# A change to a kernel

A Trainium2 kernel in Tile for eight cores. Each change is traced through the code before it is run; then its result is given, and at the end why.

## The inputs

From the reference program:

~~~python
kernel_name = 'mk_adaln_ffn_d1_seqx_r8_eb8bde'
~~~

The reference program's inputs, by name, type and shape, before any split over the cores:

~~~text
x: bfloat16 [128, 32, 256]
cond_2048: bfloat16 [128, 256]
L0_cond_W_ih: bfloat16 [256, 768]
L0_cond_W_hh: bfloat16 [256, 768]
L0_cond_b_ih: bfloat16 [768]
L0_cond_b_hh: bfloat16 [768]
L0_ffn_w_gate_up: bfloat16 [2048, 256]
L0_ffn_w_proj: bfloat16 [256, 1024]
~~~

## The kernel

This version passes the check below.

~~~python
import concourse.bass as bass
import concourse.tile as tile
from concourse import mybir
F32 = mybir.dt.float32
BF = mybir.dt.bfloat16
ACTF = mybir.ActivationFunctionType
ALU = mybir.AluOpType
ET = mybir.EngineType
B, T, D, H = 16, 32, 256, 1024
EPS = 1.1920928955078125e-07
CORES = ("core_a", "core_b", "hbm")
def input_shard_spec():
    return {
        "x": (CORES, None, None),
        "cond_2048": (CORES, None),
        "L0_ffn_w_gate_up": (CORES, None),
        "L0_ffn_w_proj": (None, CORES),
    }
def kernel(tc, ins, outs):
    nc = tc.nc
    x, cond = ins["x"], ins["cond_2048"]
    w_ih, w_hh = ins["L0_cond_W_ih"], ins["L0_cond_W_hh"]
    b_ih, b_hh = ins["L0_cond_b_ih"], ins["L0_cond_b_hh"]
    w_gu, w_pj = ins["L0_ffn_w_gate_up"], ins["L0_ffn_w_proj"]
    out = outs[0]
    group = [list(range(8))]
    with (
        tc.sbuf_pool(name="const", bufs=1) as cp,
        tc.sbuf_pool(name="work", bufs=4) as wp,
        tc.psum_pool(name="ring", bufs=1) as rp,
        tc.psum_pool(name="psum", bufs=4) as pp,
    ):
        ident = cp.tile([128, 128], BF, name="ident")
        xt = [cp.tile([128, 256], BF, name=f"xt{c}") for c in range(4)]
        wih = cp.tile([128, 2, 768], BF, name="wih")
        whh_rz = cp.tile([128, 2, 512], BF, name="whh_rz")
        whh_n = cp.tile([128, 2, 256], BF, name="whh_n")
        whv = cp.tile([128, 2, 2, 256], BF, name="whv")
        ct = cp.tile([B, 256], BF, name="ct")
        bias = cp.tile([128, 128], BF, name="bias")
        wn = cp.tile([128, 12, 64], BF, name="wn")
        x2 = cp.tile([128, 2, T * B], BF, name="x2")
        x4 = cp.tile([128, 2, T * B], BF, name="x4")
        hT = cp.tile([128, 2, T * B], BF, name="hT")
        h0 = cp.tile([128, 2, B], BF, name="h0")
        H0 = cp.tile([128, 2, B], BF, name="H0")
        ws_gu = cp.tile([128, 512], BF, name="ws_gu")
        ws_pj = cp.tile([128, 256], BF, name="ws_pj")
        ev_gu = cp.tile([128, 8, 512], BF, name="ev_gu")
        ev_pj = cp.tile([128, 8, 256], BF, name="ev_pj")
        eye2 = cp.tile([128, 12], BF, name="eye2")
        selRZ = cp.tile([128, 2, 2, B], BF, name="selRZ")
        selN = cp.tile([128, 2, B, 2], BF, name="selN")
        tRZ = cp.tile([128, 2, 2, B], F32, name="tRZ")
        tN = cp.tile([128, 2, B, 2], F32, name="tN")
        tr = [cp.tile([128, 2, B, 2], F32, name=f"tr{i}") for i in range(2)]
        ones = cp.tile([128, 1], BF, name="ones")
        mhalf = cp.tile([128, 1], F32, name="mhalf")
        warm = cp.tile([128, 8], F32, name="warm")
        pieces = [(4 * i, 4, 4) for i in range(7)] + [(28, 2, 4), (30, 2, 4)]
        groups = [(0, 8), (8, 8), (16, 8), (24, 6), (30, 2)]
        recv = [cp.tile([128, n, 256], BF, name=f"recv{i}") for i, (_, n) in enumerate(groups)]
        xtail = {}
        Rb = rp.tile([128, 16, 2, B], F32, name="Rb")
        Zb = rp.tile([128, 16, 2, B], F32, name="Zb")
        Nb = [rp.tile([128, 8, 2, B, 2], F32, name=f"Nb{i}") for i in range(2)]
        nc.vector.memset(bias[:], 0.0)
        def xsrc(t0, n):
            return x[:, t0 : t0 + n, :].rearrange("b t d -> t b d")
        def wsrc(w, lo, hi):
            return w[:, lo:hi].rearrange("(k p) n -> p k n", p=128)
        nc.sync.dma_start(out=wih[:], in_=wsrc(w_ih, 0, 768))
        nc.scalar.dma_start(out=ct[:], in_=cond[:, :])
        nc.gpsimd.dma_start(out=bias[6:12, :], in_=b_hh[:].rearrange("(m p) -> m p", p=128))
        nc.sync.dma_start(out=xt[0][:], in_=xsrc(0, 8))
        nc.scalar.dma_start(out=bias[0:6, :], in_=b_ih[:].rearrange("(m p) -> m p", p=128))
        nc.sync.dma_start(out=whh_rz[:], in_=wsrc(w_hh, 0, 512))
        nc.scalar.dma_start(out=whh_n[:], in_=wsrc(w_hh, 512, 768))
        nc.sync.dma_start(
            out=wn[:, 0:8, :].rearrange("p (a g) e -> p a (g e)", a=2),
            in_=w_gu[:, :].rearrange("(a p) d -> p a d", p=128),
        )
        nc.sync.dma_start(
            out=wn[:, 8:12, :].rearrange("p (a g) e -> p a (g e)", a=2),
            in_=w_pj[:, :].rearrange("(a p) h -> p a h", p=128),
        )
        for c in range(1, 4):
            nc.sync.dma_start(out=xt[c][:], in_=xsrc(8 * c, 8))
        for i, (t0, n) in enumerate(groups):
            if n == 8:
                xtail[i] = xt[t0 // 8]
            else:
                xtail[i] = cp.tile([n * B, 256], BF, name=f"xtail{i}")
                nc.sync.dma_start(out=xtail[i][:], in_=xsrc(t0, n))
        nc.vector.memset(warm[:], 0.0)
        nc.vector.memset(ident[:], 0.0)
        nc.vector.memset(eye2[:], 0.0)
        nc.scalar.activation(out=warm[:], in_=warm[:], func=ACTF.Silu)
        nc.gpsimd.affine_select(
            out=ident[:], in_=ident[:], compare_op=ALU.not_equal, fill=1.0,
            base=0, pattern=[[-1, 128]], channel_multiplier=1,
        )
        nc.gpsimd.affine_select(
            out=eye2[:], in_=eye2[:], compare_op=ALU.not_equal, fill=2.0,
            base=0, pattern=[[-1, 12]], channel_multiplier=1,
        )
        nc.vector.memset(ones[:], 1.0 / H)
        nc.vector.memset(mhalf[:], -0.5)
        for i in range(2):
            nc.vector.memset(tr[i][:], 0.0)
        def rows(lo, n):
            return eye2[:, lo : lo + n].unsqueeze(2).to_broadcast([128, n, B])
        nc.vector.tensor_tensor(out=selRZ[:].rearrange("p g m b -> p (g m) b"), in0=rows(0, 4), in1=rows(6, 4), op=ALU.add)
        nc.vector.tensor_copy(out=selN[:, :, :, 0], in_=rows(10, 2))
        nc.vector.scalar_tensor_tensor(out=selN[:, :, :, 1], in0=rows(4, 2), scalar=2.0, in1=rows(10, 2),
                                       op0=ALU.mult, op1=ALU.add)
        with (
            tc.collective(
                replica_groups=group,
                shared_outs=[ev_gu[:], ev_pj[:]] + [r[:] for r in recv],
                sems=2 + len(groups),
            ) as cc,
            tc.manual_schedule(engines={ET.PE, ET.Activation, ET.DVE, ET.Pool}),
        ):
            def mm(o, lhsT, rhs, start=False):
                nc.tensor.matmul(o, lhsT=lhsT, rhs=rhs, start=start, stop=False, skip_group_check=True)
            pe_q, act_q, dve_q, pool_q = [], [], [], []
            gi_q = {None: [], 0: [], 1: []}
            def x_transpose(c):
                p = pp.tile([128, 2, 128], BF, name="g")
                for k in range(2):
                    nc.tensor.transpose(p[:, k, :], xt[c][:, k * 128 : (k + 1) * 128], ident[:])
                return p
            def gi(g, t0, n, par=None, start=False):
                ts = slice(t0 * B, (t0 + n) * B)
                q = t0 % 16
                items = []
                for m in range(2):
                    for k in range(2):
                        def one(m=m, k=k):
                            w = wih[:, k, g * 256 + m * 128 : g * 256 + m * 128 + 128]
                            st = start and m == 0 and k == 0
                            if g == 2:
                                src = x4[:, k, ts].rearrange("p (t s b) -> p t s b", s=2, b=B)[:, :, par, :]
                                mm(Nb[par][:, q // 2 : (q + n) // 2, m, :, 1], w, src, start=st)
                            else:
                                src = x2[:, k, ts].rearrange("p (t b) -> p t b", b=B)
                                mm((Rb if g == 0 else Zb)[:, q : q + n, m, :], w, src, start=st)
                        items.append((max(32, n * B // (2 if g == 2 else 1)), one))
                return items
            def bias_mm(g, t0, n, par=None):
                q = t0 % 16
                if g == 2:
                    mm(Nb[par][:, q // 2 : (q + n) // 2].rearrange("p t m b s -> p t (m b s)"), bias[:],
                       selN[:].rearrange("p m b s -> p (m b s)").unsqueeze(1).to_broadcast([128, n // 2, 64]))
                else:
                    mm((Rb if g == 0 else Zb)[:, q : q + n].rearrange("p t m b -> p t (m b)"), bias[:],
                       selRZ[:, g].rearrange("p m b -> p (m b)").unsqueeze(1).to_broadcast([128, n, 32]))
            def refill(g, t0, n, par=None):
                q = t0 % 16
                if g == 2:
                    o = Nb[par][:, q // 2 : (q + n) // 2].rearrange("p t m b s -> p t (m b s)")
                    i = tN[:].rearrange("p m b s -> p (m b s)").unsqueeze(1).to_broadcast([128, n // 2, 64])
                else:
                    o = (Rb if g == 0 else Zb)[:, q : q + n].rearrange("p t m b -> p t (m b)")
                    i = tRZ[:, g].rearrange("p m b -> p (m b)").unsqueeze(1).to_broadcast([128, n, 32])
                nc.scalar.copy(o, i)
            def wb(g, half, m, k):
                ms = slice(m * 128, m * 128 + 128)
                if half:
                    return whv[:, k, 0 if g == 0 else 1, ms]
                if g == 2:
                    return whh_n[:, k, ms]
                return whh_rz[:, k, g * 256 + m * 128 : g * 256 + m * 128 + 128]
            def hr(t, half, v):
                for m in range(2):
                    for k in range(2):
                        mm(Rb[:, t % 16, m, :], wb(0, half, m, k), v[:, k, :])
            def hn(t, half, v):
                for m in range(2):
                    for k in range(2):
                        mm(Nb[t % 2][:, (t % 16) // 2, m, :, :], wb(2, half, m, k),
                           v[:, k, :].unsqueeze(2).to_broadcast([128, B, 2]))
            def hz(t, v):
                for m in range(2):
                    for k in range(2):
                        mm(Zb[:, t % 16, m, :], wb(1, False, m, k), v[:, k, :])
            hm = [cp.tile([128, 8, n * B], BF, name=f"hm{i}") for i, (_, n) in enumerate(groups)]
            sq = [cp.tile([128, 8, n * B], BF, name=f"sq{i}") for i, (_, n) in enumerate(groups)]
            todo = [8 * n for _, n in groups]
            live = [0]
            def unit(i, j0):
                t0, n, nj = pieces[i]
                nt = n * B
                gr = [q for q, (g0, gn) in enumerate(groups) if g0 <= t0 < g0 + gn][0]
                off = (t0 - groups[gr][0]) * B
                st = {}
                def pe(a):
                    if a == 0:
                        st["g"] = pp.tile([128, 2, nj, nt], F32, name="g")
                    j = j0 + a
                    for s in range(2):
                        for k in range(2):
                            o = k * 256 + (j % 2) * 128
                            mm(st["g"][:, s, a, :], ev_gu[:, 4 * s + j // 2, o : o + 128], hT[:, k, t0 * B : t0 * B + nt],
                               start=a == 0 and s == 0 and k == 0)
                    if a == nj - 1:
                        act_q.append((60 + nj * nt * 0.84, b))
                def b():
                    sl = wp.tile([128, nj, nt], BF, name="sl")
                    nc.scalar.activation(out=sl[:], in_=st["g"][:, 0], func=ACTF.Silu, scale=0.5)
                    hj = hm[gr][:, j0 : j0 + nj, off : off + nt]
                    def c():
                        nc.vector.tensor_mul(hj, sl[:], st["g"][:, 1])
                        live[0] -= 1
                        if gr == len(groups) - 1:
                            for j in range(j0, j0 + nj):
                                pe_q.append((300, lambda j=j: proj_last(j), j == 0))
                        else:
                            act_q.append((310, d))
                    def d():
                        nc.scalar.activation(out=sq[gr][:, j0 : j0 + nj, off : off + nt], in_=hj, func=ACTF.Square)
                        todo[gr] -= nj * n
                        if todo[gr] == 0:
                            pe_q[0:0] = [(288, lambda j=j: proj(gr, j), j == 0) for j in range(8)]
                    dve_q.append((70 + nj * nt * 1.04, c))
                return [(4 * max(32, nt), lambda a=a: pe(a), a == 0) for a in range(nj)]
            po = {}
            def proj(i, j):
                t0, n = groups[i]
                nt = n * B
                if j == 0:
                    po[i] = pp.tile([128, 257], F32, name="g")
                    for jj in range(8):
                        mm(po[i][:nt, 256:257], sq[i][:, jj, :], ones[:], start=jj == 0)
                p = po[i]
                mm(p[:nt, 0:256], hm[i][:, j, :], ev_pj[:, j, :])
                if j == 0:
                    ms = wp.tile([128, 1], F32, name="ms")
                    inv = wp.tile([128, 1], F32, name="inv")
                    ot = wp.tile([128, 256], BF, name="ot")
                    st = {"f": f"{i}"}
                    def e():
                        nc.vector.tensor_scalar_add(ms[:nt], p[:nt, 256:257], 4 * EPS)
                        pool_q.append(lambda: nc.gpsimd.tensor_tensor(
                            out=inv[:nt], in0=ms[:nt], in1=mhalf[:nt], op=ALU.pow))
                    po[i, "v"] = (inv, ot)
                    dve_q.insert(0, (75, e))
                if j == 7:
                    inv, ot = po[i, "v"]
                    def f(h):
                        cs = slice(128 * h, 128 * h + 128)
                        nc.vector.scalar_tensor_tensor(out=ot[:nt, cs], in0=p[:nt, cs], scalar=inv[:nt],
                                                       in1=xtail[i][:nt, cs], op0=ALU.mult, op1=ALU.add)
                        if h:
                            live[0] -= 1
                            pool_q.append(lambda: send(i, ot))
                    dve_q.append((260, lambda: f(0)))
                    dve_q.append((260, lambda: f(1)))
            def proj_last(j):
                i = len(groups) - 1
                nt = groups[i][1] * B
                if j == 0:
                    po["p"] = pp.tile([128, 256], F32, name="g")
                    po["q"] = pp.tile([128, nt], F32, name="g")
                p, q = po["p"], po["q"]
                mm(q[:nt, :], hm[i][:, j, :], hm[i][:, j, :], start=j == 0)
                if j % 4 == 3:
                    for jj in range(j - 3, j + 1):
                        mm(p[:nt, :], hm[i][:, jj, :], ev_pj[:, jj, :], start=jj == 0)
                if j == 7:
                    dg = wp.tile([128, nt], F32, name="dg")
                    ms = wp.tile([128, 1], F32, name="ms")
                    inv = wp.tile([128, 1], F32, name="inv")
                    ot = wp.tile([128, 256], BF, name="ot")
                    nc.vector.tensor_tensor_reduce(out=dg[:nt], in0=q[:nt, :], in1=ident[:nt, :nt], scale=1.0 / H,
                                                   scalar=4 * EPS, op0=ALU.mult, op1=ALU.add, accum_out=ms[:nt])
                    nc.gpsimd.tensor_tensor(out=inv[:nt], in0=ms[:nt], in1=mhalf[:nt], op=ALU.pow)
                    nc.vector.scalar_tensor_tensor(out=ot[:nt], in0=p[:nt, :], scalar=inv[:nt], in1=xtail[i][:nt],
                                                   op0=ALU.mult, op1=ALU.add)
                    pool_q.append(lambda: send(i, ot))
            def send(i, ot):
                t0, n = groups[i]
                nt = n * B
                cc.remote_dma_broadcast_einops(recv[i][:], ot[:nt], remote_sem=cc.sems[2 + i],
                                               repeat="R (t b) f -> S (R b) t f", sizes={"t": n, "b": B})
                cc.wait_inc(cc.sems[2 + i], 16, acquire=[recv[i][:]])
                nc.sync.dma_start(out=out[:, t0 : t0 + n, :], in_=recv[i][:])
            def run_pe(budget):
                while pe_q and budget > 0:
                    cost, f, need = pe_q[0]
                    if need and live[0] >= 4:
                        break
                    pe_q.pop(0)
                    live[0] += need
                    f()
                    budget -= cost
            def flush(q, budget=None):
                while q:
                    if budget is not None:
                        if q[0][0] > budget:
                            break
                        budget -= q[0][0]
                        q.pop(0)[1]()
                    else:
                        q.pop(0)()
            asum = cp.tile([128, 12], F32, name="asum")
            sc = cp.tile([128, 12], BF, name="scl")
            hf = cp.tile([128, 12], F32, name="hf")
            sg = cp.tile([128, 12, 64], BF, name="sg")
            aw = cp.tile([128, 12, 64], BF, name="aw")
            m1 = cp.tile([128, 12, 64], BF, name="m1")
            wq = cp.tile([128, 12, 64], BF, name="wq")
            qwork, qdone = [], []
            for part, lo, hi in ((0, 0, 4), (1, 4, 6)):
                qwork += [("red", i) for i in range(lo, hi)] + [("scales", part)]
                qwork += [("cmp", i) for i in range(lo, hi)] + [("mul", i) for i in range(lo, hi)]
            qcost = {"red": 133, "scales": 80, "cmp": 133, "mul": 67}
            def bc(v, q):
                return v[:, q].unsqueeze(2).to_broadcast([128, q.stop - q.start, 64])
            def qsign(q):
                nc.scalar.activation(out=sg[:, q], in_=wn[:, q], func=ACTF.Sign)
            def qabs(q):
                nc.scalar.activation(out=aw[:, q], in_=wn[:, q], func=ACTF.Abs)
            def quant(budget):
                while qwork and budget >= 66 + qcost[qwork[0][0]]:
                    kind, i0 = qwork.pop(0)
                    cost, i1 = 66 + qcost[kind], i0 + 1
                    while qwork and qwork[0][0] == kind and cost + qcost[kind] <= budget:
                        i1 = qwork.pop(0)[1] + 1
                        cost += qcost[kind]
                    budget -= cost
                    q = slice(2 * i0, 2 * i1)
                    if kind == "red":
                        nc.vector.tensor_reduce(out=asum[:, q], in_=wn[:, q], axis=mybir.AxisListType.X, op=ALU.add,
                                                apply_absolute_value=True)
                    elif kind == "scales":
                        q = slice(0, 8) if i0 == 0 else slice(8, 12)
                        nc.vector.tensor_scalar(out=sc[:, q], in0=asum[:, q], scalar1=1.0 / 64, scalar2=1e-8, op0=ALU.mult, op1=ALU.max)
                        nc.vector.tensor_scalar_mul(hf[:, q], sc[:, q], 0.5)
                        for p in range(q.start, q.stop, 4):
                            p = slice(p, p + 4)
                            nc.gpsimd.tensor_tensor(out=sg[:, p], in0=sg[:, p], in1=bc(sc, p), op=ALU.mult)
                    elif kind == "cmp":
                        nc.vector.tensor_tensor(out=m1[:, q], in0=aw[:, q], in1=bc(hf, q), op=ALU.is_gt)
                    else:
                        nc.vector.tensor_mul(wq[:, q], m1[:, q], sg[:, q])
                        if i1 in (4, 6):
                            qdone.append(i1)
            def quant_gu():
                p = pp.tile([128, 512], BF, name="g")
                w = wq[:].rearrange("p g e -> p (g e)")
                for k in range(2):
                    for a in range(2):
                        nc.tensor.transpose(p[:, k * 256 + a * 128 : k * 256 + a * 128 + 128],
                                            w[:, a * 256 + k * 128 : a * 256 + k * 128 + 128], ident[:])
                act_q.insert(0, (300, lambda: (nc.scalar.copy(ws_gu[:, 256:512], p[:, 256:512]),
                                               pool_q.append(lambda: wgather(0, ev_gu, ws_gu)))))
                act_q.insert(0, (300, lambda: nc.scalar.copy(ws_gu[:, 0:256], p[:, 0:256])))
            def quant_pj():
                p = pp.tile([128, 256], BF, name="g")
                w = wq[:].rearrange("p g e -> p (g e)")
                for a in range(2):
                    nc.tensor.transpose(p[:, a * 128 : a * 128 + 128], w[:, 512 + a * 128 : 640 + a * 128], ident[:])
                act_q.insert(0, (300, lambda: (nc.scalar.copy(ws_pj[:], p[:]),
                                               pool_q.append(lambda: wgather(1, ev_pj, ws_pj)))))
            def wgather(i, ev, ws):
                cc.remote_dma_broadcast_einops(ev[:], ws[:], remote_sem=cc.sems[i], repeat="R p f -> S p R f")
                cc.wait_inc(cc.sems[i], 16, acquire=[ev[:]])
            pc = pp.tile([128, 2, B], BF, name="g")
            for k in range(2):
                nc.tensor.transpose(pc[:, k, :], ct[:, k * 128 : (k + 1) * 128], ident[:B, :B])
            nc.vector.tensor_scalar_mul(H0[:], pc[:], 2.0)
            nc.vector.tensor_copy(h0[:], pc[:])
            p0 = x_transpose(0)
            for lo, hi in ((0, 64), (64, 128)):
                nc.vector.tensor_scalar_mul(x2[:, :, lo:hi], p0[:, :, lo:hi], 2.0)
                nc.scalar.mul(out=x4[:, :, lo:hi], in_=p0[:, :, lo:hi], mul=4.0)
            def now(items):
                for _, f in items:
                    f()
            def quarter(c):
                t0 = 4 * c
                for g, par in ((0, None), (2, 0), (2, 1), (1, None)):
                    gi_q[par] += gi(g, t0, 4, par) + [(128, lambda g=g, par=par: bias_mm(g, t0, 4, par))]
            now(gi(0, 0, 4, start=True))
            now(gi(2, 0, 4, 0, start=True))
            now(gi(1, 0, 4, start=True))
            bias_mm(0, 0, 4)
            wt, queued = None, set()
            fill, refills, later = [], [], []
            h_prev = h0[:]
            u = v = None
            ob = None
            for t in range(T):
                Rt, Nt, Zt = Rb[:, t % 16], Nb[t % 2][:, (t % 16) // 2], Zb[:, t % 16]
                trt = tr[t % 2]
                if t == 0:
                    hr(0, False, H0)
                    bias_mm(2, 0, 4, 0)
                    hn(0, False, H0)
                    bias_mm(1, 0, 4)
                    hz(0, H0)
                else:
                    hr(t, False, u)
                    hn(t, False, u)
                    hz(t, Hs)
                nc.scalar.activation(out=trt[:, :, :, 1], in_=Rt, func=ACTF.Tanh, scale=0.25)
                if t == 1:
                    for g, w in ((0, whh_rz[:, :, 0:256]), (1, whh_n[:])):
                        nc.vector.tensor_scalar_mul(whv[:, :, g, :], w, 0.5)
                elif t:
                    quant(480) if qwork else flush(dve_q, 480)
                nc.vector.tensor_tensor_scan(
                    out=Nt.rearrange("p m b s -> p (m b s)"), data0=trt[:].rearrange("p m b s -> p (m b s)"),
                    data1=Nt.rearrange("p m b s -> p (m b s)"), initial=0.0, op0=ALU.mult, op1=ALU.add)
                tz = wp.tile([128, 2, B], F32, name="tz")
                nc.scalar.activation(out=tz[:], in_=Zt, func=ACTF.Tanh, scale=0.25)
                if refills:
                    a = refills.pop(0)
                    refill(*a)
                    later.append((t + 2, a))
                v = wp.tile([128, 2, B], BF, name="v")
                nc.vector.scalar_tensor_tensor(out=v[:], in0=tz[:], scalar=1.0, in1=h_prev, op0=ALU.add, op1=ALU.mult)
                if True:
                    quant(210) if qwork else flush(dve_q, 270)
                nc.scalar.activation(out=Nt[:, :, :, 1], in_=Nt[:, :, :, 1], func=ACTF.Tanh, scale=0.25)
                u = wp.tile([128, 2, B], BF, name="u")
                nc.vector.scalar_tensor_tensor(out=u[:], in0=tz[:], scalar=1.0, in1=Nt[:, :, :, 1], op0=ALU.subtract,
                                               op1=ALU.mult, reverse0=True)
                Hs = hT[:, :, t * B : (t + 1) * B]
                nc.vector.scalar_tensor_tensor(out=Hs, in0=v[:], scalar=1.0 if t == 0 else 0.5, in1=u[:],
                                               op0=ALU.mult, op1=ALU.add)
                if t == 0:
                    now(gi(2, 0, 4, 1, start=True))
                    bias_mm(2, 0, 4, 1)
                    for f in (qsign, qabs):
                        act_q.extend([(305, lambda f=f, p=p: f(slice(4 * p, 4 * p + 4))) for p in range(3)])
                if t in (1, 4, 6):
                    quarter({1: 1, 4: 2, 6: 3}[t])
                if 3 <= t <= 5:
                    p = x_transpose(t - 2)
                    cs = slice((t - 2) * 128, (t - 1) * 128)
                    act_q.insert(0, (300, lambda cs=cs, p=p: nc.scalar.mul(out=x2[:, :, cs], in_=p[:], mul=2.0)))
                    act_q.insert(0, (300, lambda cs=cs, p=p: nc.scalar.mul(out=x4[:, :, cs], in_=p[:], mul=4.0)))
                if t == 7:
                    pt = pp.tile([128, 128], F32, name="g")
                    mm(pt[:, 0:64], bias[:], selN[:].rearrange("p m b s -> p (m b s)"), start=True)
                    mm(pt[:, 64:128], bias[:], selRZ[:].rearrange("p g m b -> p (g m b)"))
                    act_q.append((160, lambda: nc.scalar.copy(tN[:].rearrange("p m b s -> p (m b s)"), pt[:, 0:64])))
                    act_q.append((160, lambda: nc.scalar.copy(tRZ[:].rearrange("p g m b -> p (g m b)"), pt[:, 64:128])))
                if t >= 8 and t % 4 == 0 and t + 8 < T:
                    fill.extend([(0, t + 8, 4), (1, t + 8, 4), (2, t + 8, 4, 0), (2, t + 8, 4, 1)])
                for j, a in enumerate(fill):
                    if a[0] != 2 or a[3] == t % 2:
                        refills.append(a)
                        fill.pop(j)
                        break
                if 4 in qdone:
                    qdone.remove(4)
                    wt = t
                    quant_gu()
                if 6 in qdone:
                    qdone.remove(6)
                    quant_pj()
                for i, (t0, n, nj) in enumerate(pieces):
                    if i not in queued and t >= t0 + n and wt is not None and t >= wt + 5:
                        queued.add(i)
                        for j0 in range(0, 8, nj):
                            pe_q.extend(unit(i, j0))
                while later and later[0][0] <= t:
                    a = later.pop(0)[1]
                    gi_q[a[3] if a[0] == 2 else None] += gi(*a)
                spent = 0
                for q in (gi_q[(t + 1) % 2], gi_q[None]):
                    while q and spent < 500:
                        cost, f = q.pop(0)
                        f()
                        spent += cost
                run_pe((900 if wt is None or t < wt + 9 else 1400) - spent)
                flush(act_q, 620)
                flush(pool_q)
                if t + 1 < T:
                    hr(t + 1, t > 0, v)
                    hn(t + 1, t > 0, v)
                h_prev = Hs
            for i, (t0, n, nj) in enumerate(pieces):
                if i not in queued:
                    for j0 in range(0, 8, nj):
                        pe_q.extend(unit(i, j0))
            while pe_q or act_q or dve_q or pool_q:
                run_pe(1100)
                flush(act_q, 1e9)
                flush(dve_q, 1e9)
                flush(pool_q)
~~~

## The check

Each version is built for the chip and then run in the instruction-level simulator with its race detector on. The run must end, and the outputs must be finite and agree with the reference within bounds. A version can fail by a data race, a semaphore race, a deadlock, NaN or inf, wrong values, a read of memory that it has not written, or a refusal by the build. The simulator fills memory that was never written with NaN and refuses most reads of bytes that still belong to an earlier tile. Tile gives a tile its slot at its first write; tiles of one tag take their slots in the order in which the code first writes them, while other ready work may be reordered; a deadlock over slots is found when the kernel is built. The race detector takes semaphore waits and drains, with what follows from them, as order. Queue order serves between TensorE's matmuls and transposes, except in the row-tile case below; on another engine it does not order a compute instruction's write after an earlier compute instruction's read, whatever the distance. It also counts as data races, when nothing orders them, two engines on one PSUM bank and 32-partition quadrant, reads included; two matmuls from different row tiles of one tiling mode into one bank and quadrant; and two Pool instructions in which different Q7 cores both read or both write the same 16 partitions, the cores being counted from each operand's start partition. A wait on an engine's compute instruction covers its earlier compute instructions. Most reads of SBUF or PSUM bytes last written under another tensor's name are refused, padding included.

## Change 1, to the kernel above

~~~diff
--- before.py
+++ after.py
@@ -57,8 +57,8 @@
         ones = cp.tile([128, 1], BF, name="ones")
         mhalf = cp.tile([128, 1], F32, name="mhalf")
         warm = cp.tile([128, 8], F32, name="warm")
-        pieces = [(4 * i, 4, 4) for i in range(7)] + [(28, 2, 4), (30, 2, 4)]
-        groups = [(0, 8), (8, 8), (16, 8), (24, 6), (30, 2)]
+        pieces = [(4 * i, 4, 4) for i in range(7)] + [(28, 3, 4), (31, 1, 4)]
+        groups = [(0, 8), (8, 8), (16, 8), (24, 4), (28, 4)]
         recv = [cp.tile([128, n, 256], BF, name=f"recv{i}") for i, (_, n) in enumerate(groups)]
         xtail = {}
         Rb = rp.tile([128, 16, 2, B], F32, name="Rb")
@@ -214,7 +214,7 @@
                         nc.vector.tensor_mul(hj, sl[:], st["g"][:, 1])
                         live[0] -= 1
                         if gr == len(groups) - 1:
-                            for j in range(j0, j0 + nj):
+                            for j in range(j0, j0 + nj) if t0 == T - 1 else ():
                                 pe_q.append((300, lambda j=j: proj_last(j), j == 0))
                         else:
                             act_q.append((310, d))
@@ -224,7 +224,7 @@
                         if todo[gr] == 0:
                             pe_q[0:0] = [(288, lambda j=j: proj(gr, j), j == 0) for j in range(8)]
                     dve_q.append((70 + nj * nt * 1.04, c))
-                return [(4 * max(32, nt), lambda a=a: pe(a), a == 0) for a in range(nj)]
+                return [(4 * max(48, nt), lambda a=a: pe(a), a == 0) for a in range(nj)]
             po = {}
             def proj(i, j):
                 t0, n = groups[i]
@@ -242,8 +242,7 @@
                     st = {"f": f"{i}"}
                     def e():
                         nc.vector.tensor_scalar_add(ms[:nt], p[:nt, 256:257], 4 * EPS)
-                        pool_q.append(lambda: nc.gpsimd.tensor_tensor(
-                            out=inv[:nt], in0=ms[:nt], in1=mhalf[:nt], op=ALU.pow))
+                        nc.gpsimd.tensor_tensor(out=inv[:nt], in0=ms[:nt], in1=mhalf[:nt], op=ALU.pow)
                     po[i, "v"] = (inv, ot)
                     dve_q.insert(0, (75, e))
                 if j == 7:
@@ -286,7 +285,9 @@
                                                repeat="R (t b) f -> S (R b) t f", sizes={"t": n, "b": B})
                 cc.wait_inc(cc.sems[2 + i], 16, acquire=[recv[i][:]])
                 nc.sync.dma_start(out=out[:, t0 : t0 + n, :], in_=recv[i][:])
+            left = [sum(16 * 2 * n * B for _, n, _ in pieces[:7]) + 4 * 2304]
             def run_pe(budget):
+                b0 = budget
                 while pe_q and budget > 0:
                     cost, f, need = pe_q[0]
                     if need and live[0] >= 4:
@@ -295,6 +296,7 @@
                     live[0] += need
                     f()
                     budget -= cost
+                return b0 - budget
             def flush(q, budget=None):
                 while q:
                     if budget is not None:
@@ -477,7 +479,10 @@
                         cost, f = q.pop(0)
                         f()
                         spent += cost
-                run_pe((900 if wt is None or t < wt + 9 else 1400) - spent)
+                if t >= 29:
+                    run_pe(1700 - spent)
+                elif pe_q:
+                    left[0] -= run_pe(left[0] / (30 - t))
                 flush(act_q, 620)
                 flush(pool_q)
                 if t + 1 < T:
@@ -489,7 +494,7 @@
                     for j0 in range(0, 8, nj):
                         pe_q.extend(unit(i, j0))
             while pe_q or act_q or dve_q or pool_q:
-                run_pe(1100)
+                run_pe(2100)
                 flush(act_q, 1e9)
                 flush(dve_q, 1e9)
                 flush(pool_q)
~~~

### Trace

1. Hunks in order.
 - `pieces` ends with (28,3,4), (31,1,4). `groups` ends with (24,4), (28,4), so the shapes of `recv`, `xtail`, `hm`, `sq`, `todo` change for groups 3 and 4.
 - `c` queues `proj_last` only for the piece with `t0 == T - 1`.
 - The cost floor of a unit item goes from 32 to 48 columns.
 - `e` issues the Pool `pow` itself instead of through `pool_q`.
 - `left` is added and `run_pe` returns what it spent.
 - The per-step PE budget is `left[0] / (30 - t)`, or `1700 - spent` from t = 29.
 - The tail budget is 2100. Pool tags `g`, `ms`, `inv`, `sl`, `ot` are touched through order.

2. Coverage and shapes. Seven pieces of four steps cover 0..27, then 28..30 and 31. The group lookup gives piece 24 group 3, and pieces 28 and 31 group 4 with `off` 0 and 48. In group 4, `hm` is [128,8,64], so columns 0..47 and 48..63 are written by `hj`, a full cover. `todo[3]` is 8*4 = 32, and piece 24 subtracts 16 twice, reaching 0. The sum of `n` over the groups is still 32, so `recv`, `hm` and `sq` keep their totals; each of the two `xtail` tiles still costs 512 bytes a partition.

3. PSUM shapes. `st["g"]` is [128,2,4,nt] fp32: 2048 bytes at nt = 64, 1536 at 48, 512 at 16, always one bank. Only a = s = k = 0 has `start`; later columns find their bits clear and overwrite, then k = 1 adds. The Trainium skill's PSUM page states this rule for the first flagged matmul in a bank and quadrant. `q` is [64,64] and `p` is [64,256], each in its own tile with `start` at j = 0 or jj = 0.

4. Does `proj_last` read `hm[4]` before piece 28 has been written there? `c` closures pass through `act_q` and `dve_q` by append, and the units of piece 28 are appended to `pe_q` before those of piece 31. Hence c of 28/j0=0 and 28/j0=4 is emitted before c of 31/j0=0. The latter queues j 0..3 and c of 31/j0=4 queues j 4..7. At j = 3 the loop reads jj 0..3, at j = 7 it reads jj 4..7, all written. The conditional in the `for` header is legal Python, `else ()` giving no trips.

5. Direct `pow` in `e`. The operands are SBUF fp32 tiles starting at partition 0, with `ms` written by the preceding `tensor_scalar_add`; Pool touches no PSUM here. Does `f` come after it? `e` is inserted at the head of `dve_q` when j = 0 is emitted, and `f` is appended at j = 7, so `e` precedes `f` even when both are flushed in one step. With the old deferred form, such a step would have emitted `f` before the write of `inv`; the direct call removes that. The Pool queue may hold an earlier `wait_inc`, but each core issues its broadcast before that wait, in the same order on all cores.

6. Start of the unit work. `quant` budgets 210 and 480 give red0, red1 at t = 0, 1; red2-3, scales, cmp0 at t = 2; cmp1-3, mul0-1 at t = 3; mul2-3 at t = 4, so `wt` = 4. Part 1 ends at t = 5, where `quant_pj` runs. Units are queued from t = 9, after both gathers are emitted, and the `pt` copies drain at t = 7 (300+160+160 = 620). No `quant` or transpose tile of tag `g` meets the units.

7. Budget. `left` is 7*2048 + 9216 = 23552. At t = 9 it is 23552/21 = 1121, five items of 256: unit 0 and one item of unit 1. One `c` (336) fits 480 and none fits 270, so one `c` per step.
 - t = 12: c2 done, units 3 and 4 open, so `live` is 2.
 - t = 13: d3 empties `todo[0]` and proj 0 goes to the head of `pe_q`.
 - t = 14 and 15: four proj items each; f at 16.
 - Middle: proj 1 at 19..20, proj 2 wholly at t = 27 (6656/3 = 2218, eight items of 288).
 - t = 28: `e` and f(0) share the 480 slot, f(1) the 270 slot, the case of step 5. The divisor is 2, and piece 24's eight items run.
 - t = 29: c12; t = 30: c13 and d13, which queue proj 3.
The divisor never reaches 0 because `t >= 29` takes the other branch.

8. Tail. At t = 31 piece 28 is queued (31 >= 28+3; its `hT` columns end with step 30), and 1700 buys six proj 3 items. After the loop piece 31 is queued. First pass with 2100: two proj items (576) and eight of 192, so `live` = 3 with three `g` tiles. The flushes emit b, b, then e, f, f, c, c, and `live` falls to 0; `send(3)` follows. Second pass: piece 31, eight items, 1536, `live` 2, then both c's. Third pass: seven `proj_last` items of 300 use 2100 exactly. Fourth: j = 7.

9. Can slots lock up? `proj_last` counts 1 in `live` but holds two `g` tiles, q first written at j = 0 and p at j = 3. At that point the c's of every unit and proj 3's f's are emitted, so at most two tiles are live of four. Units and proj each hold one and `need and live[0] >= 4` bounds them earlier; the release is always emitted before a fifth first write. `sl` has one per open unit. The fifth `ms`, `inv` and `ot` follow group 0's last readers, `send(0)` being emitted at t = 16.

10. Sends. With n = 4, `"R (t b) f -> S (R b) t f"` maps 64 partitions into [128,4,256], matching `recv`, and `out[:, t0:t0+4, :]` matches. Each group has its own semaphore `2 + i`, and the wait of 16 did not depend on n (8, 6 and 2 used it). `xtail` [64,256] is loaded from `xsrc(24,4)` and `xsrc(28,4)`, the same rows as (t b) in `p`.

11. Last reduction. `tensor_tensor_reduce` has one PSUM input, `q[:64]`, and `ident[:64,:64]` from SBUF; `dg` is [128,64]. The diagonal picks each row's own square sum, and `ident` is written early. The moved PE items change order only between instructions whose dependencies Tile tracks; `Rb`, `Zb` and `Nb` code is untouched.

12. Weighing: no fault was found. The riskiest access is `proj_last` reading all 64 columns of `hm[4]` written by two pieces, closed by `if t0 == T - 1 else ()` with FIFO queues; the second is f with `inv`, closed by the direct `pow`. The slot count in the tail stays under four. The forecast is that this version should pass.

Verdict before the run: it passes the check (chance of passing: 90 in 100).

### Result

The version passed the check.

## Why change 1 passed

A near version read memory that it had not written, or went out of bounds:

~~~text
concourse.bass_interp.WorkerFailure: Worker process crashed during simulation: 1 (exit code 1), 2 (exit code 1), 3 (exit code 1), 4 (exit code 1), 5 (exit code 1), 6 (exit code 1), 7 (exit code 1), 8 (exit code 1)
Worker 1 raised RuntimeError: Attempt to read data for sbuf tensor inv_1584 (id: 163) accessed memory that's uninitialized
(The other workers' errors are in this exception's `raised`, and on stderr.)
~~~

From that version to this one:

~~~diff
--- before.py
+++ after.py
@@ -243,6 +243,5 @@
                     def e():
                         nc.vector.tensor_scalar_add(ms[:nt], p[:nt, 256:257], 4 * EPS)
-                        pool_q.append(lambda: nc.gpsimd.tensor_tensor(
-                            out=inv[:nt], in0=ms[:nt], in1=mhalf[:nt], op=ALU.pow))
+                        nc.gpsimd.tensor_tensor(out=inv[:nt], in0=ms[:nt], in1=mhalf[:nt], op=ALU.pow)
                     po[i, "v"] = (inv, ot)
                     dve_q.insert(0, (75, e))
~~~

The place that could break is the final scaling. `f` reads `inv` as `scalar=inv[:nt]`, and only the Pool `pow` writes `inv`. In the near version `e` put that `pow` on `pool_q`, which is flushed after the DVE work of a step.

The kernel before the change stayed safe because its PE budgets, at most 1400, or 1100 in the tail, could not emit all eight `proj` items at once, and because group 3's items start only in the tail, its piece 28 being queued at t = 30. The eighth needs a budget above 7 × 288 = 2016. So `e` and its `pow` came out a step or a pass before `f`.

The new `left[0] / (30 - t)` reaches 6656 / 3 = 2218 at t = 27 and emits all eight items for group 2. At t = 28, `flush(dve_q, 480)` runs `e` and `f(0)` together (75 + 260 = 335). With the append, `f(0)` is traced before the `pow`; Tile then has no earlier write of `inv` to order it after, and it reads unwritten bytes. The tail would repeat this for group 3 without a budget above 2016: six items come out at t = 31 and two in the first tail pass, whose one DVE flush holds `e` and both calls of `f`.

The message names `inv_1584` as uninitialized but not the reader, so the t = 28 pair is likely. Calling `nc.gpsimd.tensor_tensor` inside `e` puts the write first whenever `e` precedes `f`, which `dve_q.insert(0, (75, e))` ensures. The deciding rule comes from the code and the message: a reader must be traced after its writer.

On a chip. No chip run of this version is shown, and a pass in the simulator leaves that open.

The trace in hindsight. The forecast was right. Steps 5 and 7 decided it: `f` before the write of `inv` under the deferred form, and t = 28 as a step where this happens. The recount agrees with 23552, 1121, 2218, the t = 28 pairing and the tail passes of step 8.

Step 5 is false in "The Pool queue may hold an earlier `wait_inc`": these calls lack `block_collective=True`, so they execute nothing on Pool. The conclusion stands without it.

Step 12 placed `inv` second, behind `hm[4]`; the near run shows it as the access that breaks. The pass settles the slot count of step 9 and the send shapes of step 10.

To carry over. When a change raises the budget of a hand-written issue queue, check whether a producer deferred to another queue can now be emitted after its consumer in the same flush; here the eighth `proj` item at a budget above 2016 was the threshold for group 2, and for group 3 it was a first item emitted at t = 31, after that step's DVE flushes.
